# A change to a kernel

A Trainium2 kernel in raw Bass. Each change is traced through the code before it is run; then its result is given, and at the end why.

## The inputs

From the reference program:

~~~python
kernel_name = 'mk_hybrid_d2_jaxref_r8_54c0f6'
~~~

The reference program's inputs, by name, type and shape:

~~~text
L0_attn_a_x: float32 [4, 1024, 128]
L0_attn_a_Wqkv: float32 [128, 384]
L0_attn_a_bqkv: float32 [384]
L0_attn_a_Wo: float32 [128, 128]
L0_attn_a_bo: float32 [128]
L0_attn_b_Wqkv: float32 [128, 384]
L0_attn_b_bqkv: float32 [384]
L0_attn_b_r_sigma: float32 []
L0_attn_b_Wproj: float32 [128, 128]
L0_attn_b_bproj: float32 [128]
L0_ffn_W: float32 [8, 128, 128]
L0_ffn_b: float32 [8, 128]
L0_ffn_logits: float32 [8]
L0_ffn_u: float32 [8]
L1_attn_a_Wq: float32 [128, 128]
L1_attn_a_Wk: float32 [128, 128]
L1_attn_a_Wv: float32 [128, 128]
L1_attn_a_u: float32 [16, 8]
L1_attn_a_v: float32 [16, 8]
L1_attn_a_Wo: float32 [128, 128]
L1_attn_a_bo: float32 [128]
L1_attn_b_Wq: float32 [128, 128]
L1_attn_b_bq: float32 [128]
L1_attn_b_Wk: float32 [128, 128]
L1_attn_b_bk: float32 [128]
L1_attn_b_Wv: float32 [128, 128]
L1_attn_b_bv: float32 [128]
L1_attn_b_Wo: float32 [128, 128]
L1_attn_b_bo: float32 [128]
L1_ffn_weight: float32 [128, 128]
L1_ffn_disha: float32 [64, 128]
~~~

## The kernel

This version passes the check below. Parts that the changes do not touch are left out, as marked.

~~~python
from contextlib import ExitStack
from dataclasses import dataclass
import numpy as np
import concourse.bass as bass
from concourse import mybir
F32 = mybir.dt.float32
BF16 = mybir.dt.bfloat16
ALU = mybir.AluOpType
ACT = mybir.ActivationFunctionType
AX = mybir.AxisListType
B, T, C, H, D = 4, 1024, 128, 16, 8
P = 128
NT = T // P
HALF = 512
SLOTS = 4
STAGES = 4
MASKED, RBF, REL, ROPE = range(STAGES)
HEADS = B * H
LAST = STAGES * HEADS
EPS = 1e-5
SCALE = float(np.float32(1.0) / np.sqrt(np.float32(D)))
NOPS = 8
BIG = -1e30
QPARTS6, KPARTS6 = (0, 0, 1, 0, 2, 1), (0, 1, 0, 2, 0, 1)
BASE = 6 * D
ROW = P // 2
VCOLS = D + 1
HCOLS = NT * VCOLS
# ... lines 29 to 74 left out
    out, tick, exps, maxes, narrow = {}, 0, 0, 0, 0
# ... lines 76 to 88 left out
ROUNDS = rounds()
# ... lines 90 to 114 left out
PROJ = [2, 2, 2, 2]
STORES = [12, 12 + 4, 24, 12]
POOL_OPS = [8, 1 + 12, 6 + 16 + 1, 6 + 8]
SWAPS = [0, 0, D, 2 * D]
INTERVALS = LAST // H
# ... lines 120 to 126 left out
def interval_of(f):
    return min(f + 2, INTERVALS - 1) if f < INTERVALS - 1 else INTERVALS
# ... lines 129 to 132 left out
def centred_by_pool(j):
    return ROPE * B <= j < INTERVALS
class Plan:
    def __init__(self):
        self.at, self.fill = {}, {}
    def later(self, tick, us):
        return tick + max(1, int(np.ceil(us / self.us)))
# ... lines 140 to 153 left out
        tick = max(tick, self.free)
# ... lines 155 to 220 left out
        tick = ready
# ... lines 222 to 262 left out
PLAN = plan()
AT, FILL = PLAN.at, PLAN.fill
def records_to(i):
    return 16 * sum(STORES[k // B] for k in range(i + 1))
# ... lines 267 to 273 stand in the diff
        self.due = next(pieces, None)
    def go(self, tick):
        while self.due is not None and self.due <= tick:
            self.due = next(self.pieces, None)
def build(nc, a, k, out):
    records_k = nc.dram_tensor("records_k", [2 * H, BASE + 3, T], BF16, kind="Internal").ap()
    records_q = nc.dram_tensor("records_q", [2 * H, BASE + 3, T], BF16, kind="Internal").ap()
    records_r = nc.dram_tensor("records_r", [2 * H, BASE, T], BF16, kind="Internal").ap()
    records_h = nc.dram_tensor("records_h", [2 * H, BASE, T], BF16, kind="Internal").ap()
    heads_out = nc.dram_tensor("heads_out", [HEADS, P, 2 * P], F32, kind="Internal").ap()
    inverses = nc.dram_tensor("inverses", [2 * HALF // P // 2 * H, 2 * P], F32, kind="Internal").ap()
    ctx = ExitStack()
    with ctx:
        def sb(name, shape, dt=F32):
            return ctx.enter_context(nc.sbuf_tensor(name, shape, dt))
        def ps(name, shape):
            return ctx.enter_context(nc.psum_tensor(name, shape, F32))
        def sem(name):
            return ctx.enter_context(nc.semaphore(name))
# ... lines 293 to 297 left out
        values = sb("values", [P, 2, H * HCOLS + 24])
        after = sb("after", [P, SLOTS, HCOLS])
        zvals = sb("zvals", [P, 2, HCOLS + 24])
        osb = sb("osb", [P, SLOTS, 2 * P])
        oT = sb("oT", [P, T])
        den = sb("den", [P, T])
        dens = sb("dens", [4 * H, 2 * P])
        xn = sb("xn", [P, NT, C])
        xnT = sb("xnT", [P, T])
        proj = sb("proj", [P, 4, T])
        work = sb("work", [P, 2, T])
        parts = sb("parts", [P, 4, 3, T], BF16)
        spare = parts[:, 2:4].rearrange("p a i t -> p (a i t)")
# ... lines 311 to 322 stand in the diff
        mparts = sb("mparts", [P, 2, 3, NT], BF16)
# ... lines 324 to 327 left out
        zmask = sb("zmask", [P, NT])
        wq = sb("wq", [P, STAGES, C])
        wk = sb("wk", [P, STAGES, C])
        heads_of = sb("heads_of", [P, H])
        wv = sb("wv", [P, STAGES, C])
        wo = sb("wo", [P, STAGES, C])
        wf = sb("wf", [P, 2, C])
        wcand, bcand = (t[:, :].rearrange("p (e c) -> p e c", e=NOPS) for t in (oT, den))
        bff = sb("bff", [P, C])
        wadd = sb("wadd", [P, C])
        bo = sb("bo", [P, STAGES, C])
        bv = sb("bv", [P, STAGES, C])
        cols = sb("cols", [P, 16])
        pick = sb("pick", [P, 12, NOPS])
        sig2 = sb("sig2", [P, 2])
        neghalf = sb("neghalf", [P, 2 * H])
        minus_sigma = sb("minus_sigma", [P, 2 * H])
        ident = sb("ident", [P, P])
        identb = sb("identb", [P, P], BF16)
# ... lines 347 to 349 left out
        low_seen = sb("low_seen", [P, 8 * P], BF16)
        seen = sb("seen", [P, 3, HALF])
        low_kq = sb("low_kq", [P, P + 1], BF16)
        up_seen = sb("up_seen", [P, P], BF16)
        ring = ps("ring", [P, 6, HALF])
        ppv = ps("ppv", [P, HALF])
        pm = ps("pm", [P, HALF])
        s_x = [sem(f"s_x{i}") for i in range(B)]
        s_c0 = sem("s_c0")
        s_ck = sem("s_ck")
        s_c1 = sem("s_c1")
        s_set = sem("s_set")
# ... lines 362 to 365 left out
        s_os = [sem(f"s_os{i}") for i in range(SLOTS)]
# ... lines 367 to 379 left out
        s_pf = sem("s_pf")
        s_pc = sem("s_pc")
# ... lines 382 to 384 left out
        s_pl = sem("s_pl")
# ... lines 386 to 397 stand in the diff
        s_fb = sem("s_fb")
# ... lines 399 to 402 left out
        s_fin = sem("s_fin")
# ... lines 404 to 416 left out
        def view(n):
            return values[:, (n // H) % 2, 0:H * HCOLS].rearrange("p (h t e) -> p t h e", t=NT, e=VCOLS)
# ... lines 419 to 424 stand in the diff
            return ("fill", i - 2, i - 4, "tf", 1) if i >= 4 else ("fill", i - 2, i - 1, "ta", 1)
        def xn_before_finish(f):
            j = interval_of(f)
            if j + 1 < INTERVALS and f + 2 == j:
                return ("fill", j, j + 1, "ta", 1)
# ... lines 430 to 436 stand in the diff
        def _(sp):
# ... lines 438 to 443 stand in the diff
            def const1(dst, src):
                sp.dma_start(dst, src).then_inc(s_c1, 16)
                NC1[0] += 16
            def rowb(v, n=P):
                return v.rearrange("(o c) -> o c", o=1).to_broadcast([n, v.shape[0]])
            def load_x(b):
                sp.dma_start(x[:, b], a["L0_attn_a_x"][b].rearrange("(t p) c -> p t c", p=P)).then_inc(s_x[b], 16)
            def const_rows(s):
                keys, qs = rowset(s)
                for slot in range(SLOTS):
                    if s == RBF:
                        for c in (0, ROW):
                            e = c + BASE
                            sp.dma_start(keys[e + 3:e + 6, slot], k["ones3"].bitcast(BF16)).then_inc(s_kc[s], 16)
                            sp.dma_start(qs[e:e + 3, slot], k["ones3"].bitcast(BF16)).then_inc(s_kc[s], 16)
                    else:
                        sp.dma_start(keys[ROW + BASE:ROW + BASE + 3, slot], k["minus3"].bitcast(BF16)).then_inc(s_kc[s], 16)
                    if s == REL:
                        sp.dma_start(keys[0:ROW, slot], k["rel_rows"].bitcast(BF16)).then_inc(s_kc[s], 16)
# ... lines 463 to 499 left out
            def starts():
                for j in range(-1, INTERVALS - 1):
                    i = j + 1
                    s, lo = i // B, i % 2 * H
                    done = pool_ops_to(i)
                    if i == ROPE * B:
                        yield ROUNDS[H * j].tick
# ... lines 507 to 512 stand in the diff
                        for dst, src in (((3, 2),) if s == REL else ((2, 1), (3, 0))):
                            for d in range(D):
                                sp.dma_start(proj[d:P:D, dst], proj[(d + D // 2) % D:P:D, src]).then_inc(s_sw, 16)
                    groups = {MASKED: [(4, records_k, 0, KPARTS6), (8, records_q, 1, QPARTS6)],
                              RBF: [(5, records_k, 0, KPARTS6), (9, records_q, 1, QPARTS6)],
                              REL: [(4, records_k, 0, KPARTS6), (8, records_q, 1, QPARTS6),
                                    (16, records_r, 2, QPARTS6), (23, records_h, 3, QPARTS6)],
                              ROPE: [(10, records_k, 0, KPARTS6), (14, records_q, 1, QPARTS6)]}[s]
# ... lines 521 to 531 stand in the diff
                            if e == 0:
                                sp.wait_ge(s_pl, done + 13)
                            dst = (records_k, records_q)[e // 2]
                            sp.dma_start(dst[lo:lo + H, BASE:BASE + 3, e % 2 * HALF:(e % 2 + 1) * HALF],
                                         nparts[32 * e:32 * e + H]).then_inc(s_rec, 16)
            def finishes():
                for f in range(INTERVALS):
                    s, b, j = f // B, f % B, interval_of(f)
                    o = heads_out[b * H:(b + 1) * H]
                    yield AT["gather", j, f]
                    for slot in range(SLOTS):
                        sp.wait_ge(s_os[slot], 16 * (f + 1) * H // SLOTS)
                    if f:
                        sp.wait_ge(s_pf, FILL["fill", interval_of(f - 1), f - 1, "wo", 1] + 1)
# ... lines 546 to 554 stand in the diff
                        yield AT["spread", j, f]
                        sp.wait_ge(s_dr, 16 * (soft_before(f) + 1))
                        for g in range(4):
# ... lines 558 to 619 stand in the diff
                        if rd.n:
# ... lines 621 to 628 left out
                    if u == 3 and rd.n > 0:
# ... lines 630 to 640 stand in the diff
                sp.wait_ge(s_os[slot], 16 * LAST // SLOTS)
        @block.tensor
        def _(pe):
# ... lines 644 to 790 left out
            def take_values(n, u):
# ... lines 792 to 810 left out
                for kt, qt, at in tiles:
# ... lines 812 to 816 left out
                    mm = pe.matmul(ppv[32 * g:32 * g + 32, c:c + P], values[:, (n // H) % 2, v:v + 32],
                                   src[:, at * P:(at + 1) * P], start=u == 0 and qt < 4, stop=last,
# ... lines 819 to 829 stand in the diff
                    yield AT["fill", j, i, t, h]
                    filled(("fill", j, i, t, h))
                    bank = bank_of(("fill", j, i, t, h))
                    pe.wait_ge(ln[w]["xn"], NT * count + 4 * h + 4)
                    for n in range(4):
                        mm = pe.transpose(bank[:, n * P:(n + 1) * P], xn[:, 4 * h + n], ident[:, :])
                    mm.then_inc(s_pf, 1)
            def starts():
                for j in range(-1, INTERVALS - 1):
# ... lines 839 to 868 left out
                    if s == REL:
# ... lines 870 to 873 left out
                        for t in range(NT):
                            mm = pe.matmul(pm[:, t * H:(t + 1) * H], proj[:, 1, t * P:(t + 1) * P], heads_of[:, :],
                                           start=True, stop=True)
                        mm.then_inc(s_pf, 1)
# ... lines 878 to 883 stand in the diff
                        filled(name)
# ... lines 885 to 894 stand in the diff
                        name = ("fill", j, f, "ff", h)
                        yield AT[name]
# ... lines 897 to 911 stand in the diff
                        unit_both(rd, u)
# ... lines 913 to 928 left out
        def _(act):
# ... lines 930 to 962 left out
            def starts():
                for j in range(-1, INTERVALS - 1):
                    i = j + 1
                    s = i // B
                    if on_vector(j):
                        continue
                    if normalised_by_scalar(j):
                        yield from normalise(j, i, "a", i % B, xn_before_start(i))
                    yield from turned_norm(j, i, "ta")
                    for n, targets in enumerate(PROJECTED[s]):
                        for h in range(2):
# ... lines 974 to 992 stand in the diff
                        nc.scalar.activation(norms[:, 0], pm[:, :], ACT.Copy).then_inc(s_pc, 1)
                    if s == REL:
                        for h in range(2):
                            yield AT["take", j, i, "va", h]
                            act.wait_ge(s_pf, FILL["fill", j, i, "va", h] + 1)
                            nc.scalar.activation(view(H * i)[:, 4 * h:4 * h + 4, :, 0:D],
                                                 pm[:, :].rearrange("p (t h d) -> p t h d", t=4, h=H), ACT.Copy).then_inc(s_pc, 1)
            def finishes():
                for f in range(INTERVALS):
# ... lines 1002 to 1010 stand in the diff
            act.wait_ge(s_ck, NCK[0])
# ... lines 1012 to 1035 left out
        def _(dve):
# ... lines 1037 to 1078 left out
            def copy_max(rd):
                m = rd.n + 1
                dve.wait_ge(s_s, rd.turned() + 1)
                if soft_index(m) > 0:
# ... lines 1083 to 1091 stand in the diff
                    if t == 0 and w == "f":
                        dve.wait_ge(ln["a"]["xn"], NT * min(INTERVALS, interval_of(count) + 2))
                    if t < NT:
                        dve.bn_stats(stats[:, t], x[:, b, t]).then_inc(ln[w]["stat"], 1)
                    if t:
                        dve.wait_ge(ln[w]["stat"], NT * done + t)
                        dve.bn_aggr(meanvar[:, t - 1], stats[:, t - 1]).then_inc(ln[w]["aggr"], 1)
# ... lines 1099 to 1127 left out
            def starts():
                for j in range(-1, INTERVALS - 1):
                    i = j + 1
                    s, b = i // B, i % B
                    if not centred_by_pool(j):
# ... lines 1133 to 1135 left out
                        else:
                            dve.wait_ge(s_fx, 2 * (i - B + 1))
# ... lines 1138 to 1143 stand in the diff
                    if s == RBF:
                        yield AT["square", j, i]
                        dve.wait_ge(s_pc, FILL["fill", j, i, "pr", 3] + 1)
                        dve.tensor_tensor(work[:, 0], proj[:, 0], proj[:, 0], ALU.mult).then_inc(s_sq, 1)
                        dve.tensor_tensor(work[:, 1], proj[:, 2], proj[:, 2], ALU.mult).then_inc(s_sq, 1)
                    if s == REL and on_vector(j):
                        for h in range(2):
                            yield AT["take", j, i, "va", h]
                            dve.wait_ge(s_pf, FILL["fill", j, i, "va", h] + 1)
# ... lines 1153 to 1167 stand in the diff
                            dve.wait_ge(s_pf, FILL["fill", j, i, "va", h] + 1)
# ... lines 1169 to 1181 left out
            def finishes():
                for f in range(INTERVALS):
                    s, b, j = f // B, f % B, interval_of(f)
                    xb = x[:, b]
                    if s != RBF:
# ... lines 1187 to 1199 stand in the diff
                    if not normalised_by_scalar(j):
                        yield from normalise(j, f, "f", b, xn_before_finish(f))
                    if on_vector(j):
                        yield from turned_norm(j, f, "tf")
                    for h in range(2):
                        yield AT["take", j, f, "ff", h]
# ... lines 1206 to 1217 stand in the diff
                dve.wait_ge(s_pick, 11)
                dve.tensor_scalar(minus_sigma[:, :], neghalf[:, :], sig2[:, 1:2], None, ALU.mult).then_inc(s_pick, 1)
# ... lines 1220 to 1236 stand in the diff
            dve.tensor_reduce(pick[:, 7, 1:2], pick[:, 0], AX.X, ALU.max).then_inc(s_pick, 1)
            dve.wait_ge(s_pick, 1)
            dve.tensor_scalar(pick[:, 3], pick[:, 0], pick[:, 7, 1:2], None, ALU.subtract).then_inc(s_pick, 1)
# ... lines 1240 to 1270 left out
        def _(pool):
# ... lines 1272 to 1362 left out
            def starts():
                for j in range(-1, INTERVALS - 1):
# ... lines 1365 to 1373 left out
                    def step(ins):
                        ins.then_inc(s_pl, 1)
                        n[0] += 1
# ... lines 1377 to 1383 stand in the diff
                                step(pool.tensor_tensor(rest, src, dst[:, 0], ALU.subtract))
# ... lines 1385 to 1388 left out
                    def rotated(z, zp, into, n0, n1):
# ... lines 1390 to 1394 left out
                        step(pool.tensor_tensor(work[:, 1], zp, tables[:, n1], ALU.mult))
# ... lines 1396 to 1407 stand in the diff
                    if s == RBF:
                        if i:
                            pool.wait_ge(s_pl, done)
# ... lines 1411 to 1413 left out
                        pool.wait_ge(s_pc, FILL["fill", j, i, "nm", 0] + 1)
# ... lines 1415 to 1433 stand in the diff
                        yield AT["pool", j, "op", i, 8]
                        pool.wait_ge(s_pl, done + 8)
                        step(pool.tensor_tensor(Q[:, 0:T - 1], Q[:, 0:T - 1], K[:, 1:T], ALU.mult))
                        pool.wait_ge(s_sw, swaps_to(i))
                        if i == REL * B:
                            pool.wait_ge(s_pf, FILL["fill", j - 1, i - 1, "nm", 0] + 1)
# ... lines 1440 to 1446 stand in the diff
                    xb = x[:, b]
                    yield AT["pool", j, "bias", f]
                    if f == 0:
# ... lines 1450 to 1456 stand in the diff
                        pool.tensor_tensor(oT[:, :], oT[:, :], den[:, :], ALU.mult).then_inc(s_at, 1)
                    if centred_by_pool(j):
                        yield from centre(j, "f", f, xb)
                    else:
                        yield AT["pool", j, "devf", f]
                        deviation("f", f)
                    yield AT["pool", j, "biasf", f]
                    if s < 2:
# ... lines 1465 to 1478 stand in the diff
                    if u == 0 and rd.n > 0 and stage(rd.n - 1) == REL:
# ... lines 1480 to 1504 left out
def shape_constants():
# ... lines 1506 to 1514 left out
    tables = np.stack([every_head(own_sin[:, :T]), every_head(swap_cos[:, :T]),
                       every_head(own_sin[:, T:]), every_head(swap_cos[:, T:]),
                       every_head(np.concatenate([cos, cos])[:, :T]), every_head(np.concatenate([-sin, sin])[:, :T])])
# ... lines 1518 to 1523 left out
    return {
# ... lines 1525 to 1533 left out
        "hide_kq": np.concatenate([hide(i[:, None] % ROW + ROW * n < i[None, :]) for n in range(2)], 1),
# ... lines 1535 to 1540 stand in the diff
    }
# ... lines 1542 to 1564 left out
~~~

## The check

Each version is built for the chip and then run in the instruction-level simulator with its race detector on. The run must end, and the outputs must be finite and agree with the reference within bounds. A version can fail by a data race, a semaphore race, a deadlock, NaN or inf, wrong values, a read of memory that it has not written, or a refusal by the build. The simulator fills memory that was never written with NaN and refuses most reads of bytes that still belong to an earlier tile. The race detector takes semaphore waits and drains, with what follows from them, as order. Queue order serves between TensorE's matmuls and transposes, except in the row-tile case below; on another engine it does not order a compute instruction's write after an earlier compute instruction's read, whatever the distance. It also counts as data races, when nothing orders them, two engines on one PSUM bank and 32-partition quadrant, reads included; two matmuls from different row tiles of one tiling mode into one bank and quadrant; and two Pool instructions in which different Q7 cores both read or both write the same 16 partitions, the cores being counted from each operand's start partition. A wait on an engine's compute instruction covers its earlier compute instructions. Most reads of SBUF or PSUM bytes last written under another tensor's name are refused, padding included.

## Change 1, to the kernel above

~~~diff
--- before.py
+++ after.py
@@ -267,7 +267,7 @@
 def swaps_to(i):
     return 16 * sum(SWAPS[k // B] for k in range(i + 1))
 def pool_ops_to(i):
-    return sum(POOL_OPS[k // B] if k else 4 for k in range(i))
+    return sum(POOL_OPS[k // B] for k in range(1, i))
 class Steps:
     def __init__(self, pieces):
         self.pieces = pieces
@@ -311,12 +311,14 @@
         norms = spare[:, 0:4 * HALF].bitcast(F32).rearrange("p (a t) -> p a t", a=2)
         nparts = spare[:, 4 * HALF:7 * HALF].rearrange("p (i t) -> p i t", i=3)
         tables = sb("tables", [P, 4, T])
+        spread = tables[0:4 * H, 3, 0:4 * P].rearrange("p (g q) -> p g q", g=4)
         squares = tables[:, 2].rearrange("p (t c) -> p t c", t=NT)
         stats = sb("stats", [P, NT, 6])
         meanvar = sb("meanvar", [P, NT, 2])
         rstd = sb("rstd", [P, 2, NT])
         shift = sb("shift", [P, 2, NT])
         half_pow = sb("half_pow", [P, NT])
+        warm = sb("warm", [P, 1])
         mx = sb("mx", [P, SLOTS, 4 * NT])
         mall = sb("mall", [P, B, H, NT])
         mrest = sb("mrest", [P, NT])
@@ -386,12 +388,18 @@
         s_rec = sem("s_rec")
         s_sw = sem("s_sw")
         s_q0 = sem("s_q0")
+        s_a0 = sem("s_a0")
+        s_dset = sem("s_dset")
+        s_half = sem("s_half")
+        s_cm = sem("s_cm")
         s_tab = sem("s_tab")
         s_dn = sem("s_dn")
         s_ot = sem("s_ot")
         s_rc = sem("s_rc")
         s_dr = sem("s_dr")
         s_db = sem("s_db")
+        s_bd = sem("s_bd")
+        s_od = sem("s_od")
         s_at = sem("s_at")
         s_xb = sem("s_xb")
         s_ex = sem("s_ex")
@@ -419,6 +427,8 @@
         PROJECTED = {0: [[(0, 1)], [(1, 0)]], 1: [[(0, 2)], [(2, 3)]], 2: [[(1, 4), (2, 5)], [(0, None)]],
                      3: [[(1, 7)], [(0, 8)]]}
         def bank_of(name):
+            if name[1] == INTERVALS:
+                return ring[:, {"wo": 0, "tf": 2, "ff": 0}[name[3]] + name[4]]
             k = FILL[name] % 7
             return pm if name[1] >= 0 or k == 0 else ring[:, k - 1]
         def xn_before_start(i):
@@ -430,7 +440,8 @@
             return ("fill", interval_of(f - 1), f - 1, "tf", 1)
         block = ctx.enter_context(nc.Block())
         NC0, NCK, NC1 = [0], [0], [0]
-        SETS = 7
+        SETS = 3
+        NCM = [0]
         def soft_before(f):
             return sum(g // B != RBF for g in range(f))
         @block.sync
@@ -438,6 +449,9 @@
             def const0(dst, src):
                 sp.dma_start(dst, src).then_inc(s_c0, 16)
                 NC0[0] += 16
+            def constm(dst, src):
+                sp.dma_start(dst, src).then_inc(s_cm, 16)
+                NCM[0] += 16
             def constk(dst, src):
                 sp.dma_start(dst, src).then_inc(s_ck, 16)
                 NCK[0] += 16
@@ -507,6 +521,7 @@
                         sp.wait_ge(s_pl, done)
                         for n in range(2):
                             sp.dma_start(tables[:, n], k["tables"][4 + n]).then_inc(s_tab, 16)
+                        sp.dma_start(spread[:, :, :], k["spread"]).then_inc(s_tab, 16)
                     if s in (REL, ROPE):
                         yield AT["swap", j, i]
                         sp.wait_ge(s_pc, FILL["fill", j, i, "pr", 2 * PROJ[s] - 1] + 1)
@@ -521,11 +536,12 @@
                     for g, (ops, dst, part, which) in enumerate(groups):
                         for e in range(6):
                             yield AT["store", j, i, g, e]
-                            if e == 0 and i == 0 and g == 1:
-                                sp.wait_ge(s_q0, 4)
+                            if e == 0 and i == 0:
+                                sp.wait_ge(s_q0, 5)
                             elif e == 0:
                                 sp.wait_ge(s_pl, done + ops)
-                            sp.dma_start(dst[lo:lo + H, e * D:(e + 1) * D], parts[:, part, which[e]]).then_inc(s_rec, 16)
+                            if i or g == 0:
+                                sp.dma_start(dst[lo:lo + H, e * D:(e + 1) * D], parts[:, part, which[e]]).then_inc(s_rec, 16)
                     if s == RBF:
                         for e in range(4):
                             yield AT["store", j, i, 2, e]
@@ -546,9 +562,10 @@
                     if s != RBF:
                         for g in range(4):
                             sp.dma_start(dens[H * g:H * (g + 1)], o[:, 32 * g + D]).then_inc(s_dn, 16)
-                    for g in range(4):
-                        sp.dma_start(oT[:, g * 2 * P:(g + 1) * 2 * P], o[:, 32 * g:32 * g + D]).then_inc(s_ot, 16)
-                    if s != RBF:
+                    if j < INTERVALS:
+                        for g in range(4):
+                            sp.dma_start(oT[:, g * 2 * P:(g + 1) * 2 * P], o[:, 32 * g:32 * g + D]).then_inc(s_ot, 16)
+                    if s != RBF and j < INTERVALS:
                         yield AT["keep", j, f]
                         sp.wait_ge(s_rc, soft_before(f) + 1)
                         sp.dma_start(inverses[:, :], dens[:, :]).then_inc(s_dr, 16)
@@ -558,62 +575,72 @@
                             sp.dma_start(den[:, g * 2 * P:(g + 1) * 2 * P],
                                          inverses[H * g:H * (g + 1)].rearrange("h (o q) -> h o q", o=1)
                                          .to_broadcast([H, D, 2 * P])).then_inc(s_db, 16)
-                    if s == STAGES - 1:
+                    if j == INTERVALS:
+                        for h in range(2):
+                            sp.wait_ge(s_pc, FILL["fill", j, f, "ff", h] + 1)
+                            sp.dma_start(out[b].rearrange("(t p) c -> p t c", p=P)[:, 4 * h:4 * h + 4], x[:, b, 4 * h:4 * h + 4]).then_inc(s_fin, 16)
+                    elif s == STAGES - 1:
                         yield AT["done", j, f]
                         sp.wait_ge(s_fx, 2 * (f + 1))
                         sp.dma_start(out[b].rearrange("(t p) c -> p t c", p=P), x[:, b]).then_inc(s_fin, 16)
+            def others():
+                tick = ROUNDS[1].tick
+                def later():
+                    nonlocal tick
+                    tick += 2
+                    return tick
+                for b in range(2, B):
+                    yield later()
+                    load_x(b)
+                for n, t in enumerate((wq, wk, wv)):
+                    yield later()
+                    const1(t[:, 1], a["L0_attn_b_Wqkv"][:, n * C:(n + 1) * C])
+                small = [(cols[:, 2:3], a["L0_attn_b_bqkv"][0:C].rearrange("(c o) -> c o", o=1)),
+                         (cols[:, 3:4], a["L0_attn_b_bqkv"][C:2 * C].rearrange("(c o) -> c o", o=1)),
+                         (bv[:, 1], rowb(a["L0_attn_b_bqkv"][2 * C:3 * C])),
+                         (wcand, a["L0_ffn_W"].rearrange("e c n -> c e n")),
+                         (bcand, a["L0_ffn_b"].rearrange("(o e) n -> o e n", o=1).to_broadcast([P, NOPS, C])),
+                         (wf[:, 1], k["ffn_weight_T"]), (wadd[:, :], k["disha_twice"]),
+                         (sig2[:, 0:1], a["L0_attn_b_r_sigma"].to_broadcast([P, 1])), (neghalf[:, :], k["neghalf"])]
+                for s, (w, bias) in enumerate((("L0_attn_a_Wo", "L0_attn_a_bo"), ("L0_attn_b_Wproj", "L0_attn_b_bproj"),
+                                               ("L1_attn_a_Wo", "L1_attn_a_bo"), ("L1_attn_b_Wo", "L1_attn_b_bo"))):
+                    small += [(wo[:, s], a[w]), (bo[:, s], rowb(a[bias]))]
+                for s, n in ((2, "L1_attn_a"), (3, "L1_attn_b")):
+                    small += [(wq[:, s], a[n + "_Wq"]), (wk[:, s], a[n + "_Wk"]), (wv[:, s], a[n + "_Wv"])]
+                for n, v in ((4, a["L1_attn_a_u"]), (5, a["L1_attn_a_v"])):
+                    small.append((cols[:, n:n + 1], v.rearrange("h (d o) -> (h d) o", o=1)))
+                for n, v in ((7, a["L1_attn_b_bq"]), (8, a["L1_attn_b_bk"])):
+                    small.append((cols[:, n:n + 1], v.rearrange("(c o) -> c o", o=1)))
+                small += [(bv[:, 3], rowb(a["L1_attn_b_bv"])), (zmask[:, :], k["zmask"]), (heads_of[:, :], k["heads_of"])]
+                small += [(dst[:, :], k[n].bitcast(BF16)) for dst, n in ((low_seen, "low_seen"), (low_kq, "low_kq"), (up_seen, "up_seen"))]
+                small += [(tables[:, n], k["tables"][n]) for n in range(4)]
+                for dst, src in small:
+                    yield later()
+                    const1(dst, src)
+                yield later()
+                const_rows(RBF)
+                assert tick < ROUNDS[H - 1].tick
             load_x(0)
             const0(ident[:, :], k["ident"])
+            for n, t in ((1, wk), (0, wq)):
+                const0(t[:, 0], a["L0_attn_a_Wqkv"][:, n * C:(n + 1) * C])
+            const0(cols[:, 0:1], a["L0_attn_a_bqkv"][0:C].rearrange("(c o) -> c o", o=1))
+            const0(cols[:, 1:2], a["L0_attn_a_bqkv"][C:2 * C].rearrange("(c o) -> c o", o=1))
+            const0(wv[:, 0], a["L0_attn_a_Wqkv"][:, 2 * C:3 * C])
+            const0(bv[:, 0], rowb(a["L0_attn_a_bqkv"][2 * C:3 * C]))
             constk(pick[:, 0], rowb(a["L0_ffn_logits"]))
             constk(pick[:, 1], rowb(a["L0_ffn_u"]))
             constk(pick[:, 2], rowb(k["rank"]))
-            for n, t in enumerate((wq, wk, wv)):
-                const0(t[:, 0], a["L0_attn_a_Wqkv"][:, n * C:(n + 1) * C])
-            const0(cols[:, 0:1], a["L0_attn_a_bqkv"][0:C].rearrange("(c o) -> c o", o=1))
-            const0(cols[:, 1:2], a["L0_attn_a_bqkv"][C:2 * C].rearrange("(c o) -> c o", o=1))
-            const0(bv[:, 0], rowb(a["L0_attn_a_bqkv"][2 * C:3 * C]))
-            const0(identb[:, :], k["ident_bf"].bitcast(BF16))
+            constm(identb[:, :], k["ident_bf"].bitcast(BF16))
             for dst, n in ((halves, "halves"), (hide_qk, "hide_qk"), (hide_kq, "hide_kq")):
-                const0(dst[:, :].rearrange("p a q -> p (a q)"), k[n].bitcast(BF16))
+                constm(dst[:, :].rearrange("p a q -> p (a q)"), k[n].bitcast(BF16))
             const_rows(MASKED)
-            for b in range(1, B):
-                load_x(b)
-            for n, t in enumerate((wq, wk, wv)):
-                const1(t[:, 1], a["L0_attn_b_Wqkv"][:, n * C:(n + 1) * C])
-            const1(cols[:, 2:3], a["L0_attn_b_bqkv"][0:C].rearrange("(c o) -> c o", o=1))
-            const1(cols[:, 3:4], a["L0_attn_b_bqkv"][C:2 * C].rearrange("(c o) -> c o", o=1))
-            const1(bv[:, 1], rowb(a["L0_attn_b_bqkv"][2 * C:3 * C]))
-            for s, n in ((2, "L1_attn_a"), (3, "L1_attn_b")):
-                const1(wq[:, s], a[n + "_Wq"])
-                const1(wk[:, s], a[n + "_Wk"])
-                const1(wv[:, s], a[n + "_Wv"])
-            for n, v in ((4, a["L1_attn_a_u"]), (5, a["L1_attn_a_v"])):
-                const1(cols[:, n:n + 1], v.rearrange("h (d o) -> (h d) o", o=1))
-            for n, v in ((7, a["L1_attn_b_bq"]), (8, a["L1_attn_b_bk"])):
-                const1(cols[:, n:n + 1], v.rearrange("(c o) -> c o", o=1))
-            const1(bv[:, 3], rowb(a["L1_attn_b_bv"]))
-            start, finish = Steps(starts()), Steps(finishes())
+            load_x(1)
+            start, finish, other = Steps(starts()), Steps(finishes()), Steps(others())
             start.go(-1)
             sp.wait_ge(s_set, SETS)
             for n in range(3):
                 load(n)
-            for s, (w, bias) in enumerate((("L0_attn_a_Wo", "L0_attn_a_bo"), ("L0_attn_b_Wproj", "L0_attn_b_bproj"),
-                                           ("L1_attn_a_Wo", "L1_attn_a_bo"), ("L1_attn_b_Wo", "L1_attn_b_bo"))):
-                const1(wo[:, s], a[w])
-                const1(bo[:, s], rowb(a[bias]))
-            const1(wcand, a["L0_ffn_W"].rearrange("e c n -> c e n"))
-            const1(bcand, a["L0_ffn_b"].rearrange("(o e) n -> o e n", o=1).to_broadcast([P, NOPS, C]))
-            const1(wf[:, 1], k["ffn_weight_T"])
-            const1(wadd[:, :], k["disha_twice"])
-            const1(sig2[:, 0:1], a["L0_attn_b_r_sigma"].to_broadcast([P, 1]))
-            const1(neghalf[:, :], k["neghalf"])
-            const1(zmask[:, :], k["zmask"])
-            const1(heads_of[:, :], k["heads_of"])
-            for dst, n in ((low_seen, "low_seen"), (low_kq, "low_kq"), (up_seen, "up_seen")):
-                const1(dst[:, :], k[n].bitcast(BF16))
-            for n in range(4):
-                const1(tables[:, n], k["tables"][n])
-            const_rows(RBF)
             for rd in ROUNDS.values():
                 for u in range(rd.slots):
                     if u == 0 and rd.n >= 0:
@@ -630,11 +657,12 @@
                         evict(rd.n - 1)
                     if u == rd.turn + 1 and rd.turn >= 0:
                         place(rd)
+                    other.go(rd.tick + u)
                     start.go(rd.tick + u)
                     finish.go(rd.tick + u)
             evict(LAST - 1)
             finish.go(10 ** 6)
-            sp.wait_ge(s_fin, 16 * B)
+            sp.wait_ge(s_fin, 16 * (B + 1))
             for slot in range(SLOTS):
                 sp.wait_ge(s_ld[slot], loads_to(LAST - SLOTS + slot))
                 sp.wait_ge(s_ldm[slot], places_to(LAST - SLOTS + slot))
@@ -819,11 +847,15 @@
                                    tile_position=(0, 32 * g))
                 mm.then_inc(s_pv, 1)
             def filled(name):
-                if name[1] >= 0:
+                if name[1] == INTERVALS and name[3] == "ff":
+                    pe.wait_ge(s_pc, FILL[*name[:3], "tf", name[4]] + 1)
+                elif name[1] == INTERVALS and name[3] == "wo":
+                    pe.wait_ge(s_pc, FILL[*name[:4], 0])
+                elif 0 <= name[1] < INTERVALS:
                     pe.wait_ge(s_pc, FILL[name])
-                elif name[2:] == (0, "va", 1):
+                elif name[1] < 0 and name[2:] == (0, "va", 1):
                     pe.wait_ge(s_pc, FILL["fill", -1, 0, "ta", 0] + 1)
-                elif name[3] != "ta":
+                elif name[1] < 0 and name[3] != "ta":
                     pe.wait_ge(s_pc, FILL["fill", -1, 0, "ta", name[4] % 2] + 1)
             def turn_norm(j, i, w, count, t):
                 for h in range(2):
@@ -878,6 +910,12 @@
             def finishes():
                 for f in range(INTERVALS):
                     s, j = f // B, interval_of(f)
+                    if j == INTERVALS:
+                        pe.wait_ge(s_rc, soft_before(f) + 1)
+                        for g in range(4):
+                            mm = pe.matmul(ring[:, 4 + g // 2, g % 2 * 2 * P:(g % 2 + 1) * 2 * P], spread[:, g], dens[:, :],
+                                           start=True, stop=True)
+                        mm.then_inc(s_bd, 1)
                     for h in range(2):
                         name = ("fill", j, f, "wo", h)
                         yield AT[name]
@@ -885,10 +923,12 @@
                         if s == RBF:
                             pe.wait_ge(s_ot, 64 * (f + 1))
                         else:
-                            pe.wait_ge(s_at, soft_before(f) + 1)
+                            pe.wait_ge(s_at, soft_before(min(f, INTERVALS - 2)) + 1)
+                        if j == INTERVALS:
+                            pe.wait_ge(s_od, 2)
                         for t in range(4):
                             q = (2 * t + h) * P
-                            mm = pe.matmul(pm[:, t * P:(t + 1) * P], oT[:, q:q + P], wo[:, s], start=True, stop=True)
+                            mm = pe.matmul(bank_of(name)[:, t * P:(t + 1) * P], oT[:, q:q + P], wo[:, s], start=True, stop=True)
                         mm.then_inc(s_pf, 1)
                     yield from turn_norm(j, f, "f", f, "tf")
                     for h in range(2):
@@ -897,15 +937,18 @@
                         filled(name)
                         pe.wait_ge(s_wf, 2)
                         for t in range(4):
-                            mm = pe.matmul(pm[:, t * P:(t + 1) * P], xnT[:, (4 * h + t) * P:(4 * h + t + 1) * P], wf[:, s // 2],
+                            mm = pe.matmul(bank_of(name)[:, t * P:(t + 1) * P], xnT[:, (4 * h + t) * P:(4 * h + t + 1) * P], wf[:, s // 2],
                                            start=True, stop=True)
                         mm.then_inc(s_pf, 1)
             pe.wait_ge(s_c0, NC0[0])
-            pe.wait_ge(s_set, SETS)
             start, finish = Steps(starts()), Steps(finishes())
             start.go(-1)
+            pe.wait_ge(s_cm, NCM[0])
+            pe.wait_ge(s_set, SETS)
+            pe.wait_ge(s_dset, 3)
+            pe.wait_ge(s_q0, 4)
             for rd in ROUNDS.values():
-                if rd.n == 0:
+                if rd.n == H:
                     pe.wait_ge(s_c1, NC1[0])
                 for u in range(rd.slots):
                     if 0 < rd.n < HEADS - 2:
@@ -974,19 +1017,27 @@
                             yield AT["take", j, i, "pr", 2 * n + h]
                             if n == 0 and h == 0:
                                 if i:
+                                    act.wait_ge(s_rec, records_to(i - 1))
+                                if i > 1:
                                     act.wait_ge(s_pl, pool_ops_to(i))
-                                    act.wait_ge(s_rec, records_to(i - 1))
-                                if i == 1:
+                                if i == 2:
                                     act.wait_ge(s_c1, NC1[0])
                             act.wait_ge(s_pf, FILL["fill", j, i, "pr", 2 * n + h] + 1)
                             bank = bank_of(("fill", j, i, "pr", 2 * n + h))
                             for slot, col in targets:
-                                o = proj[:, slot, h * HALF:(h + 1) * HALF]
+                                o = proj[:, slot, h * HALF:(h + 1) * HALF] if i else parts[:, n, 0, h * HALF:(h + 1) * HALF]
                                 if col is None:
                                     ins = nc.scalar.activation(o, bank[:, :], ACT.Copy)
                                 else:
                                     ins = nc.scalar.activation(o, bank[:, :], ACT.Identity, bias=cols[:, col:col + 1])
                             ins.then_inc(s_pc, 1)
+                    if i == 0:
+                        for n in range(2):
+                            act.wait_ge(s_q0, 2 * n + 2)
+                            nc.scalar.activation(parts[:, n, 1], work[:, n], ACT.Copy).then_inc(s_a0, 1)
+                        act.wait_ge(s_q0, 6)
+                        for e in range(6):
+                            act.dma_start(records_q[0:H, e * D:(e + 1) * D], parts[:, 1, QPARTS6[e]]).then_inc(s_rec, 16)
                     if s == RBF:
                         yield AT["take", j, i, "nm", 0]
                         act.wait_ge(s_pf, FILL["fill", j, i, "nm", 0] + 1)
@@ -1002,9 +1053,19 @@
                     j = interval_of(f)
                     if on_vector(j):
                         continue
+                    if j == INTERVALS:
+                        yield AT["gather", j, f]
+                        for slot in range(SLOTS):
+                            act.wait_ge(s_os[slot], 16 * (f + 1) * H // SLOTS)
+                        act.wait_ge(s_pf, FILL["fill", interval_of(f - 1), f - 1, "wo", 1] + 1)
+                        for g in range(4):
+                            act.dma_start(oT[:, g * 2 * P:(g + 1) * 2 * P],
+                                          heads_out[f % B * H:(f % B + 1) * H, 32 * g:32 * g + D]).then_inc(s_ot, 16)
                     if normalised_by_scalar(j):
                         yield from normalise(j, f, "f", f % B, xn_before_finish(f))
                     yield from turned_norm(j, f, "tf")
+            act.wait_ge(s_half, 1)
+            nc.scalar.activation(warm[:, :], half_pow[:, 0:1], ACT.Copy)
             act.wait_ge(s_c0, NC0[0])
             start, finish = Steps(starts()), Steps(finishes())
             start.go(-1)
@@ -1083,9 +1144,9 @@
                     prev = m - 1 if soft(m - 1) else RBF * HEADS - 1
                     dve.wait_ge(s_ldm[prev % SLOTS], places_to(prev))
                 dve.tensor_copy(mrow[:, :], ring[:, rd.turned() % 3].bitcast(BF16)[0:3 * NT, 0:P]).then_inc(s_sm, 1)
-            def statistics(name, w, count, b):
+            def statistics(name, w, count, b, first=0, end=NT + 1):
                 done = sum(not centred_by_pool(interval_of(f)) for f in range(count)) if w == "f" else count
-                for t in range(NT + 1):
+                for t in range(first, end):
                     yield AT[*name, t]
                     if t == 0 and w == "a" and count:
                         dve.wait_ge(ln["f"]["xn"], NT * max(0, count - 3))
@@ -1138,6 +1199,9 @@
                         yield from statistics(("stata", j, i), "a", i, b)
                     if not normalised_by_scalar(j):
                         yield from normalise(j, i, "a", b, xn_before_start(i) if i else None)
+                    if i == 0:
+                        dve.memset(work[:, :, :], 0.0).then_inc(s_dset, 1)
+                        dve.memset(values[:, :, :], 1.0).then_inc(s_dset, 1)
                     if on_vector(j):
                         yield from turned_norm(j, i, "ta")
                         yield from project(j, i, s)
@@ -1153,15 +1217,17 @@
                             dve.tensor_copy(view(H * i)[:, 4 * h:4 * h + 4, :, 0:D],
                                             pm[:, :].rearrange("p (t h d) -> p t h d", t=4, h=H)).then_inc(s_pc, 1)
                     if i == 0:
-                        dve.wait_ge(s_pc, FILL["fill", j, i, "pr", 3] + 1)
-                        for e, (dst, source) in enumerate(((parts[:, 1, 0], proj[:, 1]), (work[:, 1], parts[:, 1, 0]),
-                                                           (parts[:, 1, 1], work[:, 1]), (parts[:, 1, 2], parts[:, 1, 1]))):
-                            if e:
-                                dve.wait_ge(s_q0, e)
-                            if e % 2 == 0:
-                                dve.tensor_copy(dst, source).then_inc(s_q0, 1)
-                            else:
-                                dve.tensor_tensor(dst, (proj[:, 1], work[:, 1])[e // 2], source, ALU.subtract).then_inc(s_q0, 1)
+                        dve.wait_ge(s_dset, 3)
+                        dve.wait_ge(s_c0, NC0[0])
+                        for n, ((slot, col),) in enumerate(PROJECTED[s]):
+                            for h in range(2):
+                                name, half = ("fill", j, i, "pr", 2 * n + h), slice(h * HALF, (h + 1) * HALF)
+                                dve.wait_ge(s_pc, FILL[name] + 1)
+                                dve.scalar_tensor_tensor(out=work[:, n, half], in0=bank_of(name)[:, :], scalar=cols[:, col:col + 1],
+                                                         in1=parts[:, n, 0, half], op0=ALU.add, op1=ALU.subtract).then_inc(s_q0, 1)
+                        for n in range(2):
+                            dve.wait_ge(s_a0, n + 1)
+                            dve.tensor_tensor(parts[:, n, 2], work[:, n], parts[:, n, 1], ALU.subtract).then_inc(s_q0, 1)
                     if s != REL:
                         for h in range(2):
                             yield AT["take", j, i, "va", h]
@@ -1187,13 +1253,23 @@
                         yield AT["recip", j, f]
                         dve.wait_ge(s_dn, 64 * (soft_before(f) + 1))
                         dve.reciprocal(dens[:, :], dens[:, :]).then_inc(s_rc, 1)
+                    if j == INTERVALS:
+                        dve.wait_ge(s_bd, 1)
+                        dve.wait_ge(s_ot, 64 * (f + 1))
+                        for g in range(2):
+                            q = slice(g * HALF, (g + 1) * HALF)
+                            dve.tensor_tensor(oT[:, q], ring[:, 4 + g], oT[:, q], ALU.mult).then_inc(s_od, 1)
                     for h in range(2):
-                        yield AT["take", j, f, "wo", h]
+                        name = ("fill", j, f, "wo", h)
+                        yield AT["take", *name[1:]]
                         dve.wait_ge(s_xb, f + 1)
-                        dve.wait_ge(s_pf, FILL["fill", j, f, "wo", h] + 1)
-                        dve.tensor_tensor(xb[:, 4 * h:4 * h + 4], pm[:, :].rearrange("p (t c) -> p t c", t=4),
+                        dve.wait_ge(s_pf, FILL[name] + 1)
+                        dve.tensor_tensor(xb[:, 4 * h:4 * h + 4], bank_of(name)[:, :].rearrange("p (t c) -> p t c", t=4),
                                           xb[:, 4 * h:4 * h + 4], ALU.add).then_inc(s_pc, 1)
-                    if not centred_by_pool(j):
+                        if j == INTERVALS:
+                            dve.wait_ge(s_pc, FILL[name] + 1)
+                            yield from statistics(("statf", j, f), "f", f, b, 4 * h, 4 * h + 4 + h)
+                    if j < INTERVALS and not centred_by_pool(j):
                         yield AT["statf", j, f, 0]
                         dve.wait_ge(s_pc, FILL["fill", j, f, "wo", 1] + 1)
                         yield from statistics(("statf", j, f), "f", f, b)
@@ -1206,12 +1282,12 @@
                         if s < 2:
                             dve.wait_ge(s_fb, f + 1)
                         dve.wait_ge(s_pf, FILL["fill", j, f, "ff", h] + 1)
-                        dve.tensor_tensor(xb[:, 4 * h:4 * h + 4], pm[:, :].rearrange("p (t c) -> p t c", t=4),
+                        dve.tensor_tensor(xb[:, 4 * h:4 * h + 4], bank_of(("fill", j, f, "ff", h))[:, :].rearrange("p (t c) -> p t c", t=4),
                                           xb[:, 4 * h:4 * h + 4], ALU.add).then_inc(s_pc, 1)
                     dve.wait_ge(s_pc, FILL["fill", j, f, "ff", 1] + 1)
                     dve.sem_inc(s_fx, 2)
             def choose():
-                yield ROUNDS[2].tick
+                yield ROUNDS[H + 1].tick
                 dve.wait_ge(s_c1, NC1[0])
                 dve.tensor_tensor(wf[:, 1], wf[:, 1], wadd[:, :], ALU.add).then_inc(s_wf, 1)
                 dve.tensor_scalar(sig2[:, 1:2], sig2[:, 0:1], 2.0, None, ALU.mult).then_inc(s_pick, 1)
@@ -1220,17 +1296,14 @@
                 dve.tensor_scalar(wf[:, 0], wcand[:, 0], pick[:, 11, 0:1], None, ALU.mult).then_inc(s_pick, 1)
                 dve.tensor_scalar(bff[:, :], bcand[:, 0], pick[:, 11, 0:1], None, ALU.mult).then_inc(s_pick, 1)
                 for e in range(1, NOPS):
-                    yield ROUNDS[2].tick + 2 * e
+                    yield ROUNDS[H + 1].tick + 2 * e
                     dve.wait_ge(s_pick, 12 + 2 * e)
                     for dst, src in ((wf[:, 0], wcand[:, e]), (bff[:, :], bcand[:, e])):
                         ins = dve.scalar_tensor_tensor(out=dst, in0=src, scalar=pick[:, 11, e:e + 1], in1=dst, op0=ALU.mult,
                                                        op1=ALU.add).then_inc(s_pick, 1)
                 dve.wait_ge(s_pick, 12 + 2 * NOPS)
                 dve.sem_inc(s_wf, 1)
-            dve.memset(mx[:, :, :], 3.0 * BIG).then_inc(s_set, 1)
-            dve.memset(work[:, :, :], 0.0).then_inc(s_set, 1)
-            dve.memset(values[:, :, :], 1.0).then_inc(s_set, 1)
-            dve.wait_ge(s_c0, NC0[0])
+            dve.memset(mx[:, :, :], 3.0 * BIG).then_inc(s_dset, 1)
             start, finish, chosen = Steps(starts()), Steps(finishes()), Steps(choose())
             start.go(-1)
             dve.wait_ge(s_ck, NCK[0])
@@ -1377,7 +1450,8 @@
                     def split(src, dst, rest):
                         for e in range(4):
                             yield AT["pool", j, "op", i, n[0]]
-                            pool.wait_ge(s_pl, done + n[0])
+                            if done + n[0]:
+                                pool.wait_ge(s_pl, done + n[0])
                             if e == 0:
                                 step(pool.tensor_copy(dst[:, 0], src))
                             elif e == 1:
@@ -1396,12 +1470,15 @@
                         yield AT["pool", j, "op", i, n[0]]
                         pool.wait_ge(s_pl, done + n[0])
                         step(pool.tensor_tensor(into, work[:, 0], work[:, 1], ALU.add))
+                    if i == 0:
+                        continue
                     K, Q, X, Y = (proj[:, e] for e in range(4))
                     yield AT["pool", j, "op", i, 0]
-                    pool.wait_ge(s_pc, FILL["fill", j, i, "pr", 2 * PROJ[s] - 1 if i else 1] + 1)
-                    if i:
-                        pool.wait_ge(s_rec, records_to(i - 1))
+                    pool.wait_ge(s_pc, FILL["fill", j, i, "pr", 2 * PROJ[s] - 1] + 1)
+                    pool.wait_ge(s_rec, records_to(i - 1))
                     if i == 1:
+                        pool.wait_ge(s_q0, 6)
+                    if i == 2:
                         pool.wait_ge(s_c1, NC1[0])
                     if i == B:
                         pool.wait_ge(s_pick, 12)
@@ -1415,19 +1492,11 @@
                         yield from split(norms[:, 0], nparts, norms[:, 1])
                     if s == ROPE:
                         if i == ROPE * B:
-                            pool.wait_ge(s_tab, 32)
+                            pool.wait_ge(s_tab, 48)
                         pool.wait_ge(s_sw, swaps_to(i))
                         for z, zp in ((Q, X), (K, Y)):
                             yield from rotated(z, zp, z, 0, 1)
-                    if i == 0:
-                        step(pool.tensor_copy(parts[:, 0, 0], K))
-                        pool.wait_ge(s_pl, 1)
-                        step(pool.tensor_tensor(work[:, 0], K, parts[:, 0, 0], ALU.subtract))
-                        pool.wait_ge(s_pl, 2)
-                        step(pool.tensor_copy(parts[:, 0, 1], work[:, 0]))
-                        pool.wait_ge(s_pl, 3)
-                        step(pool.tensor_tensor(parts[:, 0, 2], work[:, 0], parts[:, 0, 1], ALU.subtract))
-                    elif s != RBF:
+                    if s != RBF:
                         yield from split(K, parts[:, 0], work[:, 0])
                         yield from split(Q, parts[:, 1], work[:, 1])
                     if s == REL:
@@ -1440,7 +1509,7 @@
                         for e in range(2):
                             yield from rotated(X, Y, work[:, 0], 2 * e, 2 * e + 1)
                             yield from split(work[:, 0], parts[:, 2 + e], work[:, 1])
-                    assert n[0] == (POOL_OPS[s] if i else 4), (s, n[0])
+                    assert n[0] == POOL_OPS[s], (s, n[0])
             def finishes():
                 for f in range(INTERVALS):
                     s, b, j = f // B, f % B, interval_of(f)
@@ -1450,7 +1519,7 @@
                         pool.wait_ge(s_c1, NC1[0])
                     pool.wait_ge(s_fx, 2 * max(0, f - B + 1)) if f >= B else None
                     pool.tensor_tensor(xb, xb, wide(bo[:, s]), ALU.add).then_inc(s_xb, 1)
-                    if s != RBF:
+                    if s != RBF and j < INTERVALS:
                         yield AT["pool", j, "scale", f]
                         pool.wait_ge(s_ot, 64 * (f + 1))
                         pool.wait_ge(s_db, 64 * (soft_before(f) + 1))
@@ -1465,14 +1534,16 @@
                         pool.wait_ge(ln["f"]["xn"], NT * (f + 1))
                         pool.wait_ge(s_pick, 12 + 2 * NOPS)
                         pool.tensor_tensor(xb, xb, wide(bff[:, :]), ALU.add).then_inc(s_fb, 1)
-            pool.memset(half_pow[:, :], -0.5).then_inc(s_set, 1)
+            pool.memset(half_pow[:, :], -0.5).then_inc(s_half, 1)
             pool.memset(qst[0][:, :, :], 0.0).then_inc(s_set, 1)
+            pool.wait_ge(s_half, 1)
+            start, finish = Steps(starts()), Steps(finishes())
+            start.go(-1)
             pool.memset(qst_up[:, :, :], 0.0).then_inc(s_set, 1)
             pool.memset(after[:, :, :], 0.0)
             pool.memset(zvals[:, :, :], 0.0).then_inc(s_set, 1)
             pool.wait_ge(s_set, SETS)
-            start, finish = Steps(starts()), Steps(finishes())
-            start.go(-1)
+            pool.wait_ge(s_dset, 3)
             for rd in ROUNDS.values():
                 m = rd.n + 1
                 for u in range(rd.slots):
@@ -1535,6 +1606,7 @@
         "low_seen": hide((band[None, :] > i[:, None]) & ((band[None, :] < P) | (band[None, :] == P) & (i[:, None] == P - 1))),
         "low_kq": hide((wide[None, :] - 1 < i[:, None]) & ((wide[None, :] > 0) | (i[:, None] == 0))),
         "up_seen": hide(i[None, :] < i[:, None] + 2),
+        "spread": np.where(np.arange(4 * H)[:, None, None] == H * np.arange(4)[None, :, None] + i[None, None, :] // D, f(1), f(0)).astype(f),
         "zmask": np.where((i[:, None] == P - 1) & (np.arange(NT)[None, :] == NT - 1), f(BIG), f(0)).astype(f),
         "heads_of": np.where(i[:, None] // D == np.arange(H)[None, :], f(1), f(0)),
         "neghalf": np.where(i[:, None] // D == np.arange(2 * H)[None, :], f(-0.5), f(0)).astype(f),
~~~

### Trace

1. The hunks, in order.
   - `pool_ops_to` drops the four Pool operations of i=0.
   - `spread` is a view of `tables[0:64, 3, 0:512]`. `warm` is new.
   - New semaphores are `s_a0`, `s_dset`, `s_half`, `s_cm`, `s_bd` and `s_od`.
   - `bank_of` gives interval 16 ring banks 0 to 3. SETS goes from 7 to 3.
   - SP: `constm`; a `spread` load on `s_tab`; i=0 stores wait on `s_q0` and the Q stores leave SP; the last gather leaves SP; the last output is two DMAs; constants are spaced by `others()`; `s_fin` is 16*(B+1).
   - PE: new `filled` cases; a broadcast matmul in `finishes` for j==INTERVALS; initial waits are moved.
   - ACT: i=0 splits into `parts`, Q stores, the last gather, and a warm activation.
   - DVE: split statistics, memsets inside `starts`, an i=0 split from PSUM, the last `oT` multiply, and a later `choose`.
   - Pool: i=0 is skipped, `s_tab` becomes 48, the last scale is skipped, and memsets are reordered.
   - Constants: `spread` of shape [64,4,128].

2. Do the set counts agree? `s_set` now has `qst[0]`, `qst_up` and `zvals`, which is 3. `s_half` has `half_pow`. `s_dset` has `mx`, `work` and `values`, which is 3. The former seven are these same seven. DVE emits `mx` before `start.go(-1)`, and the other two precede `dve.wait_ge(s_dset, 3)`. This closes.

3. Pool counts: `pool_ops_to(1)` = 0 and `pool_ops_to(2)` = 8. Pool skips i=0 with `continue`, and at i=1 `if done + n[0]` omits a zero wait. SP at i=1 waits for 4 and 8. ACT waits only for i > 1. This closes.

4. Split at i=0: DVE makes four `s_q0` increments (n=0 halves give 1 and 2, n=1 halves give 3 and 4). ACT waits 2 and 4, then increments `s_a0` to 1 and 2. DVE waits for those and raises `s_q0` to 5 and 6. SP waits 5 for `parts[:, 0]`, and ACT waits 6 for `parts[:, 1]`. `PROJECTED[0]` maps n=0 to K with bias column 1 and n=1 to Q with column 0, as the records need. Each `scalar_tensor_tensor` has one PSUM tensor, which is legal.

5. Records at i=0: SP issues 6 and ACT 6, 12*16 = 192 = `records_to(0)`. Can i=1 stores from SP fill that count early? They wait on `s_pl`, and Pool's first i=1 operation follows `pool.wait_ge(s_rec, records_to(i - 1))`. Closed by that line.

6. `others()`: its pieces are 2 loads of x, 3 weights, 37 small ones and the RBF rows, 43 in all, hence 86 ticks after `ROUNDS[1].tick`. The assert demands less than `ROUNDS[H - 1].tick`. Tick lengths are left out. PE waits for `s_c1` at n=16, DVE `choose` waits for it at `ROUNDS[17]`, and ACT and Pool do at i=2. Stage 0's QKV biases and weights are in `s_c0`. No early reader shows.

7. `spread` bytes: `tables[:, 3]` is read by Pool in REL rotations. SP waits `s_pl, done` before the overwrite at i=12. The three DMAs give 48, and Pool waits 48. The matmul has K=64, stationary [64,128], moving [64,256] and output 256 fp32 columns, two per bank. Legal.

8. Final output: f=12, 13 and 14 give one `s_fin` DMA each and f=15 gives two, so 5*16 = 16*(B+1). The `s_ot` for f=15 comes from ACT after `wo` 1 of f=14, which follows `s_at` and so Pool's wait on the earlier `s_ot`. This closes.

9. `s_pc` in interval 16. Let `wo` 0 have FILL value q, so `wo` 1, `tf` 0, `tf` 1, `ff` 0 and `ff` 1 are q+1 to q+5, in PE program order. PE `ff` 0 waits q+3, and `ff` 1 waits q+4. The ACT gather sits after `if on_vector(j): continue`, so for `s_ot` to be met at all ACT must also own the `tf` takes. Then DVE's `ff` 0 increment and ACT's `tf` 1 increment are both free once `tf` 0 is taken. Can `ff` 0 raise the count to q+4 in place of `tf` 1? No printed wait forbids it. The body of `turned_norm` is left out, but nothing in DVE's `ff` take waits for `tf` 1. That is a possible semaphore race at the very end.

10. When is the new PE matmul block emitted? `Steps.go` runs `self.due = next(self.pieces, None)`, which resumes the body of the due piece and goes on to the next `yield`. PE `finishes` for f=14 has its last yield at `("fill", 15, 14, "ff", 1)`. When that tick comes, `next` emits the four `ff` 1 matmuls, enters f=15, computes j=16, and emits `pe.wait_ge(s_rc, soft_before(f) + 1)` before the first `yield AT[name]` of f=15. The wait therefore sits at the f=14 tick and not at any tick of interval 16.

11. What must happen before that wait is met? `soft_before(15)` = 11, so the wait is for 12. DVE's twelfth reciprocal waits `s_dn` at 64*12. SP's `dens` DMAs for f=15 follow `sp.wait_ge(s_os[slot], 16 * (f + 1) * H // SLOTS)` = 16*64 on each of 4 slots, which is all 256 heads evicted. Every head's values come from PE matmuls into `ppv`.

12. Is PE finished with all heads at the tick of `ff` 1 of f=14? `interval_of(14)` = min(16, 15) = 15, and interval 15 is the one that holds rounds from 16*15 = 240. Batch 14 is heads 224 to 239, so its finish can start inside the interval, at a guess with about a dozen rounds left. The exact AT comes from the plan, whose lines are left out. Only if it lay beyond PE's last values matmul would the wait be harmless. The naming of f=14 under interval 15, with only f=15 under INTERVALS, points to a place inside the rounds.

13. With PE stopped inside interval 15, its remaining score and values matmuls are not issued, since they follow on its queue. The last heads are not evicted, `s_os` stays below 1024, SP never issues the last `dens` DMAs, DVE never makes the twelfth reciprocal, and `s_rc` stays at 11. That is a cycle.

14. Do the other engines have the same slip? ACT has `yield AT["gather", j, f]` before its waits. DVE has `yield AT["recip", j, f]` before `s_bd`, and SP yields its gather. Only PE lacks one.

15. Weighing: the PE wait on `s_rc` hoisted into the f=14 piece is met first, and blocks on every schedule if that piece lies inside the rounds. The `s_pc` ambiguity of step 9 comes later and would count only if the run got there. The forecast is a hang with PE waiting for `s_rc` to reach 12.

Verdict before the run: it deadlocks (chance of passing: 14 in 100).

### Result

The version deadlocked.

~~~text
DeadlockException: Deadlock detected!
simulate(): machine quiescent with 45 timeline(s) still parked — deadlock:
  core 0 I-3501: parked on SemWait { wait: SyncWait { sync_type: semaphore, id: 128, ant_name: Some("s_st"), wait_mode: sem_ge_imm, wait_value: Some(3264), wait_reg: None }, receive_overhead_ns: 0 }
  core 0 I-41973: parked on SemWait { wait: SyncWait { sync_type: semaphore, id: 166, ant_name: Some("s_rc"), wait_mode: sem_ge_imm, wait_value: Some(12), wait_reg: None }, receive_overhead_ns: 29 }
  core 0 I-53090: parked on SemWait { wait: SyncWait { sync_type: semaphore, id: 128, ant_name: Some("s_st"), wait_mode: sem_ge_imm, wait_value: Some(3262), wait_reg: None }, receive_overhead_ns: 4 }
[cut]
~~~

## Trying a fix

Steps 10 to 13 found it: I-41973 waits for `s_rc` at 12, which only PE's block for f=15 asks; the `s_st` waits are other instructions', and the list is cut. PE needs a `yield` before that wait. Step 9's `s_pc` ambiguity is mended in DVE's take.

~~~diff
--- before.py
+++ after.py
@@ -912,4 +912,5 @@
                     s, j = f // B, interval_of(f)
                     if j == INTERVALS:
+                        yield AT["fill", j, f, "wo", 0]
                         pe.wait_ge(s_rc, soft_before(f) + 1)
                         for g in range(4):
@@ -1282,4 +1283,6 @@
                         if s < 2:
                             dve.wait_ge(s_fb, f + 1)
+                        if j == INTERVALS:
+                            dve.wait_ge(s_pc, FILL["fill", j, f, "tf", 1] + 1)
                         dve.wait_ge(s_pf, FILL["fill", j, f, "ff", h] + 1)
                         dve.tensor_tensor(xb[:, 4 * h:4 * h + 4], bank_of(("fill", j, f, "ff", h))[:, :].rearrange("p (t c) -> p t c", t=4),
~~~

The added `yield` holds the broadcast block back to the tick of `wo` 0 of f=15, likely after the last values matmul; the second `yield` of that tick costs nothing. DVE's `ff` 0 increment now follows `tf` 1, so PE's wait at q+4 is unambiguous, and `tf` 1 needs nothing from `ff` 0. The main risk is a fault in the rewritten start or tail that the deadlock hid. Chance of passing: 70 in 100.

The patched version passed the check.

The run confirms that the deadlock is gone (simulator only; not run on a chip). The `yield` cures it and takes back none of the change. That the tick of `wo` 0 of f=15 comes late enough rests on the left-out plan, and the pass bears it out. The `s_pc` hunk was not tested alone, so its need is not proven; it gives up DVE's `ff` 0 take ahead of ACT's `tf` 1, while PE's `ff` 0 keeps its early start. That `tf` 1 needs nothing from `ff` 0 partly rests on the left-out `turned_norm`.

## Why change 1 failed

The rule comes from the code: in `Steps.go` whatever stands before a generator's next `yield` is emitted with the previous piece. Before the change PE's `finishes` met `yield AT[name]` of `wo` 0 before any wait of a new f, so each wait took its own tick.

A chip would hang too (not run): the Trainium skill on debugging hangs lists unsatisfiable semaphore waits as a cause.

The trace in hindsight. The forecast was right, and steps 10 to 13 decided it. The recount gives 43 pieces and 86 ticks, `s_rec` 192, `s_fin` 80, 11 and 12 for `s_rc`, and 1024 for `s_os`.

Step 12 rested on the unprinted plan for the tick of f=14's `"ff"` 1, and its "about a dozen rounds left" was a guess. The deadlock bears out that the tick lay before PE's last needed matmul.

Step 9's possible fault, `ff` 0 standing in for `tf` 1 on `s_pc`, was not reached in the failing run. The patched version rules it out with DVE's wait for `tf` 1, so no run shows whether the check would have refused it.

To carry over. When a wait is added to a generator that emits by ticks, check which `yield` stands before it. The wait is emitted with that `yield`'s piece, which at the top of a loop body is the previous trip's last, and in-order work that must satisfy it may be queued behind it.
